# A change to a kernel

A Trainium2 kernel in raw Bass. Each change is traced through the code before it is run; then its result is given, and at the end why.

## The inputs

From the reference program:

~~~python
kernel_name = 'mk_seq_preln_d1_jaxref_r2_746ca2'
~~~

The reference program's inputs, by name, type and shape:

~~~text
L0_attn_x: float32 [8, 1024, 512]
L0_attn_w_qkv: float32 [512, 1536]
L0_attn_wo: float32 [512, 512]
L0_attn_lambda_q1: float32 [32]
L0_attn_lambda_q2: float32 [32]
L0_attn_lambda_k1: float32 [32]
L0_attn_lambda_k2: float32 [32]
L0_attn_norm_w: float32 [16, 32]
L0_ffn_fast_b: float32 [16, 16]
L0_ffn_w_fc: float32 [2048, 512]
L0_ffn_w_proj: float32 [512, 2048]
L0_ffn_u: float32 [2048, 16]
L0_ffn_v: float32 [16, 512]
L0_ffn_gate: float32 []
~~~

## The kernel

This version passes the check below. Parts that the changes do not touch are left out, as marked.

~~~python
import numpy as np
import concourse.bass as bass
from concourse import mybir
from contextlib import ExitStack
F32 = mybir.dt.float32
FR = mybir.dt.float32r
BF16 = mybir.dt.bfloat16
I32 = mybir.dt.int32
ALU = mybir.AluOpType
ACT = mybir.ActivationFunctionType
AX = mybir.AxisListType
B, S, E, H, HD = 8, 1024, 512, 16, 32
HID, RANK = 2048, 16
NP = H // 2
G = 16 * NP
SCALE = float(1.0 / np.sqrt(np.float32(HD)))
# ... lines 17 to 19 left out
NPAIR = B * NP
NSLOT = 16 * NPAIR
NC = 2 * B
# ... lines 23 to 35 left out
def turned(P):
    return min(12 + P // 4 * 4 + (0, 0, 2, 3)[P % 4], 4 * NC)
def turn_at(P, d):
    C, r = P // 4 + 3, P % 4
    if C >= NC or r == 0:
# ... lines 41 to 46 left out
def build(nc, x, wqkv, wo, lq1, lq2, lk1, lk2, norm_w, fast_b, w_fc, w_proj, u, v, gate, out):
# ... lines 48 to 50 left out
    vsc = nc.dram_tensor("v_scratch", [2, NP, 128, 8, 64], F32, kind="Internal").ap()
    out_rows = out.rearrange("b s e -> (b s) e")
    with ExitStack() as top:
        ps = top.enter_context(nc.psum_tensor("ps", [128, 8, 512], F32))
        def sem(name):
            return top.enter_context(nc.semaphore(name))
        def sbuf(ctx, name, shape, dt=F32):
            return ctx.enter_context(nc.sbuf_tensor(name, shape, dt))
        ident = sbuf(top, "ident", [128, 128])
# ... lines 60 to 64 left out
        eps5, eps6, neglam, gatec = small[:, 0:1], small[:, 1:2], small[:, 2:3], small[:, 3:4]
        dt_ = small[:, 8:16]
        g1 = top.enter_context(ExitStack())
        with ExitStack() as al:
# ... lines 69 to 74 left out
            fba = sbuf(al, "fba", [128, 128])
            vrep = sbuf(al, "vrep", [128, E])
# ... lines 77 to 89 left out
        wqh = sbuf(g1, "wqh", [128, 4, 3 * E], FR)
        wql = sbuf(g1, "wql", [128, 4, 3 * E], FR)
        xth = sbuf(g1, "xth", [128, 2, 4, 512], FR)
        xtl = sbuf(g1, "xtl", [128, 2, 4, 512], FR)
        xin = sbuf(g1, "xin", [128, 4, E])
        stg = sbuf(g1, "stg", [128, 2, 2, 512], FR)
        vsg = sbuf(g1, "vsg", [128, 2, E])
        with ExitStack() as al:
# ... lines 98 to 102 left out
            on1 = sbuf(al, "on1", [128, 128])
# ... lines 104 to 114 left out
        pr = sbuf(g1, "pr", [128, NPB, 2, 2, 512])
        acc = sbuf(g1, "acc", [128, 2, 2 * S])
        qst = sbuf(g1, "qst", [128, RING, 2, S], FR)
        kst = sbuf(g1, "kst", [128, RING, 2, S], FR)
        vst = sbuf(g1, "vst", [128, RING, 8, 64])
        woh = sbuf(g1, "woh", [128, 4, E], FR)
        wol = sbuf(g1, "wol", [128, 4, E], FR)
        rl = sbuf(g1, "rl", [128, 2, E])
        ot = sbuf(g1, "ot", [128, E])
        sq = sbuf(g1, "sq", [128, E])
        on = sbuf(g1, "on", [128, E])
# ... lines 126 to 132 stand in the diff
        mh = sbuf(g1, "mh", [32, 2, 128], FR)
        mv = sbuf(g1, "mv", [128, 4, 2])
        st6 = sbuf(g1, "st6", [128, 4, 6])
# ... lines 136 to 141 stand in the diff
        wos = acc[:, 0, :].rearrange("p (k n) -> p k n", k=4)
        s_small, s_x, s_wo, s_xr, s_x2 = (sem(n) for n in ("s_small", "s_x", "s_wo", "s_xr", "s_x2"))
        s_w = [sem(f"s_w{k}") for k in range(4)]
        s_stp = [sem(f"s_stp{k}") for k in range(STG)]
        s_stg = [sem(f"s_stg{k}") for k in range(2)]
        s_vsg = [sem(f"s_vsg{k}") for k in range(2)]
        s_ring = [sem(f"s_ring{k}") for k in range(RING)]
        s_shift = [sem(f"s_shift{k}") for k in range(RING)]
        s_va = [sem(f"s_va{k}") for k in range(RING)]
        s_vb = [sem(f"s_vb{k}") for k in range(RING)]
        s_wf = [sem(f"s_wf{k}") for k in range(2)]
        s_u, s_fb = sem("s_u"), sem("s_fb")
        s_x2l = [sem(f"s_x2l{k}") for k in range(2)]
        s_out = [sem(f"s_out{k}") for k in range(4)]
        s_pool, s_cst, s_wh, s_wl, s_woh, s_wol, s_lame, s_lamv = (
            sem(n) for n in ("s_pool", "s_cst", "s_wh", "s_wl", "s_woh", "s_wol", "s_lame", "s_lamv"))
        s_lnv, s_lna = sem("s_lnv"), sem("s_lna")
        s_xt, s_xth, s_xtl, s_tile, s_qh, s_ql, s_qx, s_v, s_flv, s_flp = (
# ... lines 160 to 168 stand in the diff
        s_yt, s_yh, s_yl, s_zp, s_za, s_zv, s_up, s_rb, s_sb, s_hh, s_hl, s_dn, s_dfin, s_fo, s_res = (
            sem(n) for n in ("s_yt", "s_yh", "s_yl", "s_zp", "s_za", "s_zv", "s_up", "s_rb", "s_sb", "s_hh", "s_hl",
                             "s_dn", "s_dfin", "s_fo", "s_res"))
        def stage(Q):
            return stp[:, Q % STG] if Q < 16 else stg[:, Q % 2]
        def stored(e, Q):
            if Q < 16:
                e.wait_ge(s_stp[Q % STG], 48 * (Q // STG + 1))
# ... lines 177 to 182 left out
        fb4 = fast_b.unsqueeze(1).broadcast_to([RANK, 4, RANK])
        def x_chunk(C):
            return x[C // 2, (C % 2) * 512:(C % 2) * 512 + 512, :].rearrange("(t p) e -> p t e", p=128)
        def wf_part(i, a):
            sc, col = (scf, 4 * i + a) if i < 4 else (scp, i - 4)
            return sc, col, slice(a * 512, a * 512 + 512)
        def gpsimd_program(e):
            e.memset(ident[:], 0.0).then_inc(s_pool, 1)
            e.memset(ind[:], 1.0).then_inc(s_pool, 1)
            e.memset(eps5, 1e-5).then_inc(s_pool, 1)
            e.memset(eps6, 1e-6).then_inc(s_pool, 1)
            e.wait_ge(s_pool, 4)
            e.affine_select(out=ident[:], in_=ident[:], compare_op=ALU.not_equal, fill=1.0, base=0,
                            pattern=[[-1, 128]], channel_multiplier=1).then_inc(s_pool, 1)
            e.affine_select(out=ind[:], in_=ind[:], compare_op=ALU.is_ge, fill=0.0, base=0, pattern=[[-16, 8]],
                            channel_multiplier=1).then_inc(s_pool, 1)
# ... lines 199 to 210 stand in the diff
            e.dma_start(xin[:], x_chunk(C)).then_inc(s_x, 16)
        def sync_store_qk(e, b, c, i):
            m, Q = TILES[i], (2 * b + c) * 8 + i
            sc = (qsc if m < 4 else ksc)[b % 2, m % 4]
            e.wait_ge(s_qh, Q + 1)
            e.wait_ge(s_ql, Q + 1)
            if c == 0 and b >= 2:
                last = (b - 2) * NP + 2 * (m % 4)
# ... lines 219 to 223 left out
        def sync_store_v(e, b, c, st):
            t, V = 4 * c + st, (2 * b + c) * 4 + st
            e.wait_ge(s_v, V + 1)
            if b >= 2 and t in (0, 4):
                last = (b - 1) * NP - 1
                for r in range(RING):
                    e.wait_ge((s_vb if t else s_va)[r], 16 * ((last - 1 + (last - 1 + r) % 2) // 2 + 1))
            e.dma_start(vsc[b % 2, :, :, t, :].rearrange("q p d -> p q d"),
                        vsg[:, V % 2, :].rearrange("p (q d) -> p q d", q=NP)).then_inc(s_vsg[V % 2], 16)
# ... lines 233 to 237 left out
                sync_store_v(e, C // 2, C % 2, i - 8)
        def sync_load_qk(e, P):
            b, q = divmod(P, NP)
            r, tile, s0 = P % RING, q // 2, 4 * (q % 2)
            for m in (tile, tile + 4):
                stored(e, 2 * b * 8 + tile_of(m))
                stored(e, (2 * b + 1) * 8 + tile_of(m))
            if P >= RING:
# ... lines 246 to 252 stand in the diff
                                sc[b % 2, tile, s0 + 2 * hh:s0 + 2 * hh + 2].rearrange("j c d s -> (c d) j s")) \
                        .then_inc(s_ring[r], 16)
        def sync_load_v(e, P, half):
            b, q = divmod(P, NP)
            r, t0 = P % RING, 4 * half
            V = (2 * b + half) * 4 + 3
            e.wait_ge(s_vsg[1], 16 * (V // 2 + 1))
            e.wait_ge(s_vsg[0], 16 * ((V - 1) // 2 + 1))
            if P >= RING:
                e.wait_ge(s_pv, 16 * (P - RING) + 16)
            e.dma_start(vst[:, r, t0:t0 + 4, :], vsc[b % 2, q, :, t0:t0 + 4, :]).then_inc((s_vb if half else s_va)[r], 16)
        def sync_shift(e, P):
            r = P % RING
            e.wait_ge(s_gdve, 34 * (P + 1))
            e.wait_ge(s_flv, 6 * (P // NP + 1))
# ... lines 268 to 281 left out
        def sync_low_rank(e):
            for r in range(2):
                e.wait_ge(s_vsg[r], 16 * 2 * NC)
            e.dma_start(us[:], u.rearrange("(t p) r -> p t r", p=128)).then_inc(s_u, 16)
            e.wait_ge(s_pool, 9)
            for t8 in range(8):
                e.dma_start(fba[16 * t8:16 * t8 + 16, :].rearrange("p (q c) -> p q c", q=4)[:, :, 0:16], fb4) \
                    .then_inc(s_fb, 16)
            for q4 in range(4):
                e.dma_start(vrep[32 * q4:32 * q4 + 16, :], v).then_inc(s_fb, 16)
        def sync_post(e, X, d):
            if not 0 <= X < NPAIR:
                return
            b, p = divmod(X, NP)
            if d == 13:
                if X:
                    e.wait_ge(s_x2, 16 * X)
                e.dma_start(xr[:], x[b].rearrange("(d g) e -> g d e", g=32)[4 * p:4 * p + 4]).then_inc(s_xr, 16)
            if d == 16:
                e.wait_ge(s_x2v, X + 1)
                rows = x2d[b * S:(b + 1) * S, :].rearrange("(d g) e -> g d e", g=32)[4 * p:4 * p + 4]
                e.dma_start(rows, xr[:]).then_inc(s_x2, 16)
# ... lines 304 to 306 left out
        def sync_rows(e, n):
            e.wait_ge(s_x2, 16 * NP * (n // 2 + 1))
# ... lines 309 to 319 left out
        def sync_program(e):
# ... lines 321 to 326 left out
            for i in range(4):
                e.dma_start(nw[32 * i:32 * i + 32, :], nwr[i // 2], allow_slow_non_contiguous=True) \
# ... lines 329 to 340 left out
            for P in range(NPAIR):
                w, more = P // 4, 3 * P + 24 < 24 * B
                for d in range(8):
                    if d == 0 and P + 1 < NPAIR:
                        sync_load_qk(e, P + 1)
                    if d == 6 and P + 1 < NPAIR:
                        sync_shift(e, P + 1)
                    if d in (2, 4, 6) and more:
                        sync_store(e, 3 * P + 24 + d // 2 - 1)
                    if d in (2, 7) and P + 1 < NPAIR:
                        sync_load_v(e, P + 1, d // 7)
                    if d == 7 and P % 4 == 3 and w + 4 < NC:
                        sync_x(e, w + 4)
# ... lines 354 to 360 stand in the diff
                    sync_posts(e, P, d)
            sync_post(e, NPAIR - 3, 16)
            sync_rows(e, 0)
            sync_post(e, NPAIR - 2, 13)
            sync_rows(e, 1)
            sync_post(e, NPAIR - 2, 16)
            sync_post(e, NPAIR - 1, 13)
            sync_post(e, NPAIR - 1, 16)
# ... lines 369 to 378 left out
        def pe_turn(e, C, k, bk):
            e.wait_ge(s_lnv, 16 * (C + 1))
            for st in range(4):
                t = e.transpose(ps[:, bk, st * 128:(st + 1) * 128], xin[:, st, k * 128:(k + 1) * 128], ident[:])
# ... lines 383 to 389 left out
        def pe_tile(e, T, bk, n0, n1):
# ... lines 391 to 393 left out
            for n in range(n0, n1):
                k, part = divmod(n, 3)
                if i == 0 and part == 0:
                    e.wait_ge(s_xtl, 4 * C + k + 1)
# ... lines 398 to 408 left out
        def pe_flag(e, b, n):
            if n == 0:
                e.wait_ge(s_flv, 6 * b + 2)
                if b:
                    e.wait_ge(s_rln, 2 * (b * NP - 1))
                else:
                    e.wait_ge(s_xtl, 12)
# ... lines 416 to 422 left out
        def pe_shift(e, flag, P):
            r, base_pe, base_dve = P % RING, 33 * P, 34 * P
            with e.If(flag > 0):
# ... lines 426 to 430 left out
                for i in range(32):
                    sl, st = i // 8, i % 8
                    rows = slice(64 * (sl // 2), 64 * (sl // 2) + 48)
# ... lines 434 to 440 left out
                e.transpose(ps[:, 0, 0:128], mx[:], ident[:]).then_inc(s_gpe, 1)
# ... lines 442 to 444 left out
        def pe_score(e, P, k, c):
# ... lines 446 to 454 left out
            for hh in range(2):
                rows = slice(64 * hh, 64 * hh + ROWS)
# ... lines 457 to 459 left out
        def pe_pv(e, gg):
# ... lines 461 to 464 left out
                e.wait_ge(s_va[r], 16 * (P // RING + 1))
            if k == 4:
                e.wait_ge(s_vb[r], 16 * (P // RING + 1))
            if t == 0:
                if P:
                    e.wait_ge(s_pt, 2 * (P - 1) + j + 1)
                else:
# ... lines 472 to 481 stand in the diff
                    ins = e.matmul(ps[32 * c4:32 * c4 + 32, 4 + j, :], vst[:, r, t, 32 * hh:32 * hh + 32],
                                   pr[:, sl, c, hh, :], start=(t == 0), stop=(t == 7), skip_group_check=True)
            ins.then_inc(s_pv, 1)
        def pe_sum(e, X, j):
            e.wait_ge(s_add, n_add(X, j, 7))
            bk = sum_bank(X, j)
            if bk == 3:
                e.wait_ge(s_exp, 2 * NSLOT)
            elif j == 0:
                e.wait_ge(s_rln, 2 * X)
                e.wait_ge(s_flv, 6 * min((X + 1) // NP + 1, B) - 1)
            else:
                e.wait_ge(s_rln, 2 * X + 1)
                if X >= 2:
                    e.wait_ge(s_x2v, X - 1)
            for hh in range(2):
                for c in range(2):
                    c4 = 2 * hh + c
                    t = e.matmul(ps[32 * c4:32 * c4 + 32, bk, :], ones[:], acc[:, j, (2 * c + hh) * 512:(2 * c + hh + 1) * 512],
                                 start=True, stop=True, skip_group_check=True)
            t.then_inc(s_sum, 1)
        def pe_post(e, X, d):
# ... lines 504 to 524 stand in the diff
                    e.wait_ge(s_otl, X + 1)
                    e.wait_ge(s_rln, 2 * X + 5 if X < NPAIR - 2 else 2 * NPAIR - (X == NPAIR - 2))
                    e.wait_ge(s_wol, 1)
                    if X == NPAIR - 1:
                        e.wait_ge(s_yl, 4)
                    if X:
                        e.wait_ge(s_x2v, X)
                for kk in range(2 * d - 28, 2 * d - 26):
                    for i, (o_, w_) in enumerate(((oth, woh), (oth, wol), (otl, woh))):
                        t = e.matmul(ps[:, 7, :], o_[:, kk, :], w_[:, kk, :], start=(kk == 0 and i == 0),
                                     stop=(kk == 3 and i == 2))
                if d == 15:
                    t.then_inc(s_owo, 1)
        def pe_posts(e, P, d):
            for a in range(3, 0, -1):
                pe_post(e, P - a, 8 * (a - 1) + d)
        def pe_up(e, n, i):
            bf, uu = n % 2, n * 16 + i
            bk = 4 + uu % 2
# ... lines 544 to 553 stand in the diff
            for k in range(4):
                for y_ in (yh, yl):
                    e.matmul(ps[:, bk, :], tT[:, k, i * 128:(i + 1) * 128], y_[:, bf, k, :], start=(m == 0), stop=False)
                    m += 1
            if i == 0:
                e.wait_ge(s_za, 2 * (n + 1))
                e.wait_ge(s_zv, 2 * (n + 1))
            e.matmul(ps[:, bk, :], w2s[:, i * 128:(i + 1) * 128], zt[:, bf, :], start=False, stop=True) \
# ... lines 562 to 580 left out
        def pe_turn_rows(e, n, k):
# ... lines 582 to 589 left out
            else:
                e.wait_ge(s_tt, 32)
                e.wait_ge(s_rln, 2 * NPAIR)
            for st in range(4):
                t = e.transpose(ps[:, bk, st * 128:(st + 1) * 128], xn[:, st, k * 128:(k + 1) * 128], ident[:])
# ... lines 595 to 605 left out
        def pe_ternary(e, i, m):
# ... lines 607 to 612 left out
            for k in range(4):
                t = e.transpose(ps[:, 6, k * 128:(k + 1) * 128], tt[:, (4 * m + k) * 128:(4 * m + k + 1) * 128], ident[:])
            t.then_inc(s_ttr, 1)
        def pe_low_rank_factors(e):
            e.wait_ge(s_exp, 2 * NSLOT)
            e.wait_ge(s_w2v, 1)
            for g in range(2):
                t = e.transpose(ps[:, 1, g * 128:(g + 1) * 128], us[:, 8 * g:8 * g + 8, :].rearrange("p t r -> p (t r)"),
                                ident[:])
            t.then_inc(s_w2p, 1)
            e.wait_ge(s_fb, 16 * 12)
            for k in range(4):
                t = e.transpose(ps[:, 0, k * 128:(k + 1) * 128], vrep[:, k * 128:(k + 1) * 128], ident[:])
            t.then_inc(s_w2p, 1)
        def pe_low_rank_weights(e, n):
            bk = 2 + n % 2
            e.wait_ge(s_w2v, 2 if n < 2 else n + 1)
            if n == 1:
                e.wait_ge(s_rln, 2 * NPAIR)
# ... lines 632 to 636 left out
        def pe_row_scales(e):
            e.wait_ge(s_pool, 10)
            e.wait_ge(s_prow, 1)
            e.wait_ge(s_w2v, 2)
            e.matmul(ps[:, 1, :], on1[:], dg[:].rearrange("p a n -> p (a n)"), start=True, stop=True) \
                .then_inc(s_w2p, 1)
        def tensor_program(e):
            e.wait_ge(s_pool, 7)
            for k in range(4):
                pe_turn(e, 0, k, k)
            for T in range(24):
# ... lines 648 to 650 left out
                else:
                    e.wait_ge(s_xtl, T + 1)
                pe_tile(e, T, T % 4, 0, 12)
                if 6 <= i < 10:
                    k = i - 6
                    if C:
                        e.wait_ge(s_xtl, 4 * C + k + 1)
# ... lines 658 to 663 left out
            for P in range(NPAIR):
                q = P % NP
                for d in range(8):
# ... lines 667 to 680 left out
                    if d in PIECES and 3 * P + 24 < 24 * B:
                        a, n0, n1 = PIECES[d]
                        T = 24 + 3 * P + a
                        if n0 == 0:
                            if T > 24:
                                tile_read(e, T - 1)
                            else:
                                e.wait_ge(s_xtl, 12)
                        pe_tile(e, T, 6, n0, n1)
                    if q == NP - 1 and P + 1 < NPAIR:
                        if d in (2, 3):
                            pe_flag(e, P // NP + 1, d - 2)
                        if d == 4:
                            flag = load_flag(e, P // NP + 1)
                    if turn_at(P, d):
                        e.wait_ge(s_pt, 2 * P + (1 if d == 6 else 0))
                        pe_turn(e, *turn_at(P, d))
                    pe_posts(e, P, d)
                    if last and d >= 6:
                        pe_ternary(e, P - (NPAIR - NP), d - 6)
                    if last and d < 2 and P > NPAIR - NP:
                        pe_ternary(e, P - (NPAIR - NP) - 1, d + 2)
# ... lines 703 to 712 left out
            pe_post(e, NPAIR - 2, 14)
            pe_post(e, NPAIR - 2, 15)
            pe_low_rank_factors(e)
            pe_sum(e, NPAIR - 1, 1)
            pe_low_rank_weights(e, 0)
            pe_low_rank_weights(e, 1)
            pe_row_scales(e)
            pe_post(e, NPAIR - 1, 3)
            pe_low_rank_weights(e, 2)
# ... lines 722 to 728 stand in the diff
                    pe_up(e, n, i)
                    if i:
                        pe_down(e, n, i - 1)
                    elif n:
                        pe_down(e, n - 1, 15)
                    if n == 0 and i == 1:
                        pe_post(e, NPAIR - 1, 14)
                        pe_post(e, NPAIR - 1, 15)
# ... lines 737 to 742 left out
        def act_ln(e, C, mv_, ln_, rs_):
            e.wait_ge(s_lnv, 16 * C + 8)
            e.activation(ln_[:, 0:4], mv_[:, :, 1], ACT.Ln, bias=eps5).then_inc(s_lna, 1)
            e.wait_ge(s_lna, 2 * C + 1)
            e.activation(rs_[:, 0:4], ln_[:, 0:4], ACT.Exp, scale=-0.5).then_inc(s_lna, 1)
        def act_turn(e, C, k, bk):
# ... lines 749 to 751 left out
            e.activation(xth[:, C % 2, k, :], ps[:, bk, :], ACT.Copy).then_inc(s_xth, 1)
        def act_tile(e, T, bk):
            C, i = divmod(T, 12)
            e.wait_ge(s_tile, T + 1)
            if i < 8:
# ... lines 757 to 766 left out
                e.activation(stage(Q)[:, 0, :], ps[:, bk, :], ACT.Copy).then_inc(s_qh, 1)
            else:
                V = 4 * C + i - 8
                if V >= 2:
                    e.wait_ge(s_vsg[V % 2], 16 * (V // 2))
                e.activation(vsg[:, V % 2, :], ps[:, bk, :], ACT.Copy, scale=TINY).then_inc(s_v, 1)
        def act_exp(e, P, k, c):
# ... lines 774 to 785 left out
            e.activation(pr[:, sl, c, :, :], ps[:, 2 * c:2 * c + 2, :], ACT.Exp, scale=SCALE).then_inc(s_exp, 1)
        def act_sum_ln(e, X, j):
            e.wait_ge(s_sum, 2 * X + j + 1)
            if X:
                e.wait_ge(s_ot, X)
            e.activation(rl[:, j, :], ps[:, sum_bank(X, j), :], ACT.Ln, scale=TINY).then_inc(s_rln, 1)
        def act_sum_exp(e, X, j):
            e.wait_ge(s_rln, 2 * X + j + 1)
            e.activation(rl[:, j, :], rl[:, j, :], ACT.Exp, scale=-1.0).then_inc(s_rex, 1)
        def act_post(e, X, d, half):
            if not 0 <= X < NPAIR:
                return
# ... lines 798 to 819 stand in the diff
        def act_magnitudes(e, i, a):
            e.wait_ge(s_wf[i % 2], 16 * (i // 2 + 1))
            if i:
                e.wait_ge(s_tern, 4 * i)
            cs = wf_part(i, a)[2]
            total = scf[:, 3, 4 * i + a:4 * i + a + 1] if i < 4 else scq[:, i - 4, a:a + 1]
            e.activation(ta[:, cs], wf[:, i % 2, cs], ACT.Abs, accum_out=total).then_inc(s_abs, 1)
        def act_ternary(e, i, m):
            u4 = 4 * i + m
            e.wait_ge(s_ttr, u4 + 1)
            if u4 == 0:
                e.wait_ge(s_xtl, 4 * NC)
            if u4 == 16:
                stored(e, 8 * NC - 1)
                stored(e, 8 * NC - 2)
            dst = tT[:, :, u4 * 128:(u4 + 1) * 128] if i < 4 else tP[:, 4 * m:4 * m + 4, (i - 4) * 128:(i - 3) * 128]
            e.activation(dst, ps[:, 6, :].rearrange("p (k n) -> p k n", k=4), ACT.Copy).then_inc(s_tt, 1)
        def act_turn_rows(e, n, k):
# ... lines 838 to 840 left out
            e.activation(yh[:, n % 2, k, :], ps[:, 6 + k % 2, :], ACT.Copy).then_inc(s_yh, 1)
        def act_low_rank(e, n):
# ... lines 843 to 845 left out
            e.activation(zt[0:64, n % 2, :], ps[0:64, 6, :], ACT.Copy).then_inc(s_za, 1)
            if n:
                e.wait_ge(s_zv, 2 * n)
            e.activation(zq[64:96, :], ps[64:96, 6, :], ACT.Copy).then_inc(s_za, 1)
        def scalar_program(e):
            e.preload_act_table_set("natural_log_exp_and_others")
            for k in range(4):
                e.wait_ge(s_w[k], 16)
                e.activation(wqh[:, k, :], wst[:, k, :], ACT.Copy).then_inc(s_wh, 1)
            e.wait_ge(s_lamv, 4)
            e.activation(dt_[:, 2:4], dt_[:, 0:2], ACT.Exp).then_inc(s_lame, 1)
            e.wait_ge(s_pool, 4)
# ... lines 858 to 860 left out
            for T in range(24):
# ... lines 862 to 867 left out
                if T == 20:
                    e.wait_ge(s_wo, 16)
                    e.activation(woh[:], wos, ACT.Copy).then_inc(s_woh, 1)
            for P in range(NPAIR):
                w, more = P // 4, 3 * P + 24 < 24 * B
                tile = P - (NPAIR - NP)
                for d in range(8):
# ... lines 875 to 881 left out
                    if P % 4 == 0 and d == 6 and w + 3 < NC:
# ... lines 883 to 887 left out
                        act_tile(e, 24 + 3 * P + d // 2, 6)
                    if turn_at(P, d):
                        act_turn(e, *turn_at(P, d))
                    if d in (2, 3) and tile >= 0:
                        act_magnitudes(e, tile, 2 * d - 3)
                    act_posts(e, P, d, 1)
                    if d >= 6 and tile >= 0:
                        act_ternary(e, tile, d - 6)
                    if d < 2 and tile >= 1:
                        act_ternary(e, tile - 1, d + 2)
                    act_exp(e, P, k + 1, 1)
            act_ternary(e, 7, 2)
            act_ternary(e, 7, 3)
            act_post(e, NPAIR - 1, 1, 0)
            e.wait_ge(s_w2p, 2)
            e.wait_ge(s_tern, 32)
            e.wait_ge(s_ttr, 32)
            vps = ps[:, 0, :].rearrange("p (k n) -> p k n", k=4)
            e.activation(vth[:, :, 0:96], vps[:, :, 0:96], ACT.Copy)
            e.activation(vtl[:, :, 96:128], vps[:, :, 96:128], ACT.Copy).then_inc(s_vta, 1)
# ... lines 908 to 922 stand in the diff
                    e.wait_ge(s_up, uu + 1)
                    if uu >= 2:
                        e.wait_ge(s_sb, uu - 1)
                    e.activation(rb[:, uu % 2, :], ps[:, 4 + uu % 2, :], ACT.Relu, scale=scf[:, 0, i:i + 1]) \
                        .then_inc(s_rb, 1)
                    e.wait_ge(s_sb, uu + 1)
                    if uu >= 3:
                        wait_down(e, uu - 3)
                    e.activation(hh_[:, uu % 3, :], sb2[:, uu % 2, :], ACT.Copy).then_inc(s_hh, 1)
# ... lines 932 to 950 left out
        def dve_newton(e, C, mv_, ln_, rs_):
            h, g = ln_[:, 8:12], ln_[:, 16:20]
            e.wait_ge(s_lna, 2 * C + 2)
            e.tensor_tensor(h, rs_[:, 0:4], rs_[:, 0:4], ALU.mult).then_inc(s_lnv, 1)
            e.wait_ge(s_lnv, 16 * C + 8)
            e.tensor_scalar(g, mv_[:, :, 1], 1e-5, -0.5, ALU.add, ALU.mult).then_inc(s_lnv, 1)
            e.wait_ge(s_lnv, 16 * C + 10)
            e.tensor_tensor(h, h, g, ALU.mult).then_inc(s_lnv, 1)
            e.wait_ge(s_lnv, 16 * C + 11)
            e.scalar_tensor_tensor(out=rs_[:, 8:12], in0=h, scalar=1.5, in1=rs_[:, 0:4], op0=ALU.add, op1=ALU.mult) \
                .then_inc(s_lnv, 1)
        def dve_apply(e, C, i, xin_, xout_, mv_, rs_):
            e.wait_ge(s_lnv, 16 * C + 12)
            e.tensor_scalar(xout_[:, i, :], xin_[:, i, :], mv_[:, i, 0:1], rs_[:, 8 + i:9 + i], ALU.subtract, ALU.mult) \
# ... lines 965 to 985 left out
        def dve_turn(e, C, k, bk):
            e.wait_ge(s_xth, 4 * C + k + 1)
            e.tensor_tensor(xtl[:, C % 2, k, :], ps[:, bk, :], xth[:, C % 2, k, :], ALU.subtract).then_inc(s_xtl, 1)
        def dve_low(e, T, bk):
            C, i = divmod(T, 12)
            if i < 8:
                Q = C * 8 + i
                e.wait_ge(s_qh, Q + 1)
                e.tensor_tensor(stage(Q)[:, 1, :], ps[:, bk, :], stage(Q)[:, 0, :], ALU.subtract).then_inc(s_ql, 1)
        def dve_bound(e, T):
            C, i = divmod(T, 12)
            if i < 8:
# ... lines 998 to 1001 left out
                e.tensor_reduce(nmx[:, col:col + 1], stage(Q)[:, 0, :], AX.X, ALU.max, apply_absolute_value=True) \
                    .then_inc(s_qx, 1)
        def dve_flag(e, b, n):
            if n == 0:
# ... lines 1006 to 1010 left out
                e.tensor_tensor(nmx[:, 24:28], nmx[:, 16:20], nmx[:, 20:24], ALU.mult).then_inc(s_flv, 1)
            if n == 1:
# ... lines 1013 to 1015 left out
                e.tensor_reduce(nfl[:, 4:5], nfl[:, 0:4], AX.X, ALU.max).then_inc(s_flv, 1)
            if n == 2:
                e.wait_ge(s_flp, 2 * b + 2)
                e.tensor_copy(fl[:], ps[0:1, 7, 8:9]).then_inc(s_flv, 1)
                if b:
                    e.wait_ge(s_shift[1], 64 * (b * NP // 2))
                e.memset(mh[:].bitcast(F32), 0.0).then_inc(s_flv, 1)
        def dve_shift(e, flag, P):
            base_pe, base_dve = 33 * P, 34 * P
            with e.If(flag > 0):
                e.wait_ge(s_flv, 6 * (P // NP + 1))
                if P:
                    e.wait_ge(s_shift[(P - 1) % 2], 64 * ((P - 1) // 2 + 1))
                for i in range(32):
                    e.wait_ge(s_gpe, base_pe + i + 1)
                    e.tensor_reduce(mx[:, i:i + 1], ps[:, 2 * (i % 2):2 * (i % 2) + 2, :], AX.XY, ALU.max) \
                        .then_inc(s_gdve, 1)
                e.wait_ge(s_gpe, base_pe + 33)
                e.tensor_scalar(mh[:, 0, :], ps[0:32, 0, 0:128], -1.0, None, ALU.mult).then_inc(s_gdve, 1)
                e.wait_ge(s_gdve, base_dve + 33)
                e.scalar_tensor_tensor(out=mh[:, 1, :], in0=ps[0:32, 0, 0:128], scalar=-1.0, in1=mh[:, 0, :], op0=ALU.mult,
                                       op1=ALU.subtract).then_inc(s_gdve, 1)
            with e.Else():
                e.sem_inc(s_gdve, 34)
        def dve_add(e, P, k):
# ... lines 1041 to 1046 left out
            if t == 1:
                if P:
                    e.wait_ge(s_sum, 2 * (P - 1) + j + 1)
# ... lines 1050 to 1053 left out
                e.wait_ge(s_add, n_add(P, j, t - 1))
                old = acc[:, j, :]
            e.tensor_tensor(acc[:, j, :], old, new, ALU.add).then_inc(s_add, 1)
        def dve_post(e, X, d, half):
            if not 0 <= X < NPAIR:
                return
            p = X % NP
            if d == 1 and half == 0:
# ... lines 1062 to 1089 stand in the diff
        def dve_sum(e, X):
            e.wait_ge(s_rex, 2 * X + 1)
            e.wait_ge(s_pv, 16 * X + 8)
            e.tensor_tensor(rl[:, 0, :], ps[:, 4, :], rl[:, 0, :], ALU.mult).then_inc(s_pt, 1)
        def n_scale(i):
            return 7 * i + max(i - 4, 0)
        def dve_ternary_scale(e, i):
            fc, c = i < 4, n_scale(i)
            sc, c0, n = (scf, 4 * i, 4) if fc else (scp, i - 4, 1)
            cols = slice(c0, c0 + n)
            e.wait_ge(s_abs, 4 * i + 4)
            if not fc:
                e.tensor_reduce(scp[:, 3, cols], scq[:, i - 4, :], AX.X, ALU.add).then_inc(s_scl, 1)
                c += 1
                e.wait_ge(s_scl, c)
            e.tensor_scalar(sc[:, 0, cols], sc[:, 3, cols], 1.0 / (512 if fc else 2048), 1e-5, ALU.mult, ALU.max) \
                .then_inc(s_scl, 1)
            e.wait_ge(s_scl, c + 1)
            e.tensor_scalar(sc[:, 1, cols], sc[:, 0, cols], 0.5, None, ALU.mult).then_inc(s_scl, 1)
            e.tensor_scalar(sc[:, 2, cols], sc[:, 0, cols], -0.5, None, ALU.mult).then_inc(s_scl, 1)
# ... lines 1110 to 1113 left out
        def dve_ternary(e, i, a):
# ... lines 1115 to 1118 left out
            e.scalar_tensor_tensor(out=tt[:, cs], in0=wf[:, i % 2, cs], scalar=sc[:, 1, col:col + 1], in1=ta[:, cs],
                                   op0=ALU.is_gt, op1=ALU.subtract).then_inc(s_tern, 1)
        def dve_low_rank_u(e):
# ... lines 1122 to 1125 left out
            e.tensor_scalar(scf[:, 2, :], scf[:, 1, :], gatec, None, ALU.mult).then_inc(s_lru, 1)
            e.wait_ge(s_lru, 2)
            e.wait_ge(s_u, 16)
            for t in range(16):
                ins = e.tensor_scalar(us[:, t, :], us[:, t, :], scf[:, 2, t:t + 1], None, ALU.mult)
            ins.then_inc(s_w2v, 1)
        def dve_low_rank_weights(e, n):
            e.wait_ge(s_w2a, n + 1)
# ... lines 1134 to 1147 stand in the diff
            for i in range(2):
                e.tensor_tensor(lam[:, 2 * i, :], lam[:, 2 * i, :], lam[:, 2 * i + 1, :], ALU.mult).then_inc(s_lamv, 1)
            e.wait_ge(s_lamv, 2)
            for i in range(2):
                e.tensor_reduce(dt_[:, i:i + 1], lam[:, 2 * i, :], AX.X, ALU.add).then_inc(s_lamv, 1)
            e.tensor_scalar(nw[:], nw[:], 1.0 - LAMBDA_INIT, None, ALU.mult).then_inc(s_lamv, 1)
            for k in range(4):
                e.wait_ge(s_wh, k + 1)
                e.tensor_tensor(wql[:, k, :], wst[:, k, :], wqh[:, k, :], ALU.subtract).then_inc(s_wl, 1)
            e.wait_ge(s_lame, 1)
            e.tensor_tensor(dt_[:, 4:5], dt_[:, 3:4], dt_[:, 2:3], ALU.subtract).then_inc(s_lamv, 1)
            e.wait_ge(s_lamv, 6)
            e.tensor_scalar(neglam, dt_[:, 4:5], -LAMBDA_INIT, None, ALU.add).then_inc(s_lamv, 1)
            for n in range(6, 11):
                dve_ln_step(e, 0, n)
            e.wait_ge(s_lamv, 7)
# ... lines 1164 to 1180 left out
            e.tensor_tensor(wol[:], wos, woh[:], ALU.subtract).then_inc(s_wol, 1)
# ... lines 1182 to 1186 left out
            for P in range(NPAIR):
                w, q, more = P // 4, P % NP, 3 * P + 24 < 24 * B
                for d in range(8):
                    for half in range(2):
                        if half == 1 and turn_at(P, d):
                            dve_turn(e, *turn_at(P, d))
                        if d == 5 and half == 0:
                            dve_sum(e, P)
                        dve_posts(e, P, d, half)
                        if d in (1, 3, 5) and half == 1 and more:
                            dve_low(e, 24 + 3 * P + d // 2, 6)
                        if (d, half) in ((2, 1), (4, 0), (6, 0)) and more:
                            dve_bound(e, 24 + 3 * P + d // 2 - 1)
                        if P % 4 < 2 and w + 3 < NC:
                            for n in (rest if P % 4 else steps).get((d, half), ()):
                                dve_ln_step(e, w + 3, n)
                        if q == NP - 1 and P + 1 < NPAIR and (d, half) in ((1, 1), (2, 1), (3, 1)):
                            dve_flag(e, P // NP + 1, d - 1)
                        tile = P - (NPAIR - NP)
                        if tile >= 0 and (d, half) == (4, 0):
                            dve_ternary_scale(e, tile)
                        if tile >= 0 and (d, half) in ((5, 1), (6, 0)):
                            for a in range(2):
                                dve_ternary(e, tile, 2 * (d - 5) + a)
                        if tile == 6 and (d, half) == (0, 0):
                            dve_low_rank_u(e)
                        dve_add(e, P, 2 * d + half)
                        if q == NP - 1 and P + 1 < NPAIR and (d, half) == (4, 0):
                            flag = load_flag(e, P // NP + 1)
                        if P + 1 < NPAIR and (d, half) == (5, 0):
                            dve_shift(e, flag, P + 1)
            dve_post(e, NPAIR - 3, 16, 0)
            e.wait_ge(s_fb, 16 * 12)
            e.wait_ge(s_pv, NSLOT)
            for t8 in range(8):
                e.tensor_scalar(fbm[:, t8, :], fba[:], ind[:, t8:t8 + 1], None, ALU.mult)
            e.wait_ge(s_w2p, 1)
            e.wait_ge(s_sum, 2 * NPAIR)
            e.tensor_copy(ut[:].rearrange("p g n -> p (g n)"), ps[:, 1, 0:256]).then_inc(s_w2v, 1)
            for n in range(4):
                ins = e.tensor_scalar(dg[:, n, :], ident[:], scp[:, 0, n:n + 1], None, ALU.mult)
            ins.then_inc(s_prow, 1)
            dve_post(e, NPAIR - 1, 1, 0)
            dve_post(e, NPAIR - 2, 16, 0)
            e.wait_ge(s_vta, 1)
            low = slice(96, 128)
            e.tensor_tensor(vth[:, :, low], ps[:, 0, :].rearrange("p (k n) -> p k n", k=4)[:, :, low], vtl[:, :, low],
                            ALU.subtract).then_inc(s_vtv, 2)
            dve_low_rank_weights(e, 0)
            dve_low_rank_weights(e, 1)
            e.wait_ge(s_w2p, 5)
            e.tensor_copy(prow[:], ps[:, 1, :]).then_inc(s_prow, 1)
            for n in range(5):
# ... lines 1240 to 1252 stand in the diff
                    e.wait_ge(s_rb, uu + 1)
                    if uu >= 2:
                        e.wait_ge(s_hh, uu - 1)
                    e.tensor_tensor(sb2[:, uu % 2, :], rb[:, uu % 2, :], rb[:, uu % 2, :], ALU.mult).then_inc(s_sb, 1)
                    e.wait_ge(s_hh, uu + 1)
                    e.tensor_tensor(hl_[:, uu % 3, :], sb2[:, uu % 2, :], hh_[:, uu % 3, :], ALU.subtract) \
                        .then_inc(s_hl, 1)
                    if n == 0 and i == 2:
                        dve_post(e, NPAIR - 1, 16, 0)
# ... lines 1262 to 1267 left out
                    if n + 1 < NB2:
# ... lines 1269 to 1271 left out
                        if 10 <= i < 14:
                            dve_turn_rows(e, n + 1, i - 10)
# ... lines 1274 to 1279 left out
        def dve_turn_rows(e, n, k):
            e.wait_ge(s_yh, 4 * n + k + 1)
            e.tensor_tensor(yl[:, n % 2, k, :], ps[:, 6 + k % 2, :], yh[:, n % 2, k, :], ALU.subtract).then_inc(s_yl, 1)
        def dve_low_rank(e, n):
            e.wait_ge(s_za, 2 * (n + 1))
            e.tensor_tensor(zt[64:96, n % 2, :], ps[64:96, 6, :], zq[64:96, :], ALU.subtract).then_inc(s_zv, 1)
            e.tensor_copy(zt[96:128, n % 2, :], ps[96:128, 6, :]).then_inc(s_zv, 1)
        def dve_finish(e, n, rt):
# ... lines 1288 to 1290 left out
            else:
                e.wait_ge(s_owo, NPAIR)
            e.tensor_tensor(fo[:, rt, :], ps[:, rt, :], prow[:], ALU.mult).then_inc(s_fo, 1)
        def dve_residual(e, n, rt):
            e.wait_ge(s_fo, 4 * n + rt + 1)
            e.tensor_tensor(fo[:, rt, :], fo[:, rt, :], x2[:, n % 2, rt, :], ALU.add).then_inc(s_res, 1)
# ... lines 1297 to 1324 left out
~~~

## The check

Each version is built for the chip and then run in the instruction-level simulator with its race detector on. The run must end, and the outputs must be finite and agree with the reference within bounds. A version can fail by a data race, a semaphore race, a deadlock, NaN or inf, wrong values, a read of memory that it has not written, or a refusal by the build. The simulator fills memory that was never written with NaN and refuses most reads of bytes that still belong to an earlier tile.

## Change 1, to the kernel above

~~~diff
--- before.py
+++ after.py
@@ -126,7 +126,6 @@
         oth = sbuf(g1, "oth", [128, 4, 128], FR)
         otl = sbuf(g1, "otl", [128, 4, 128], FR)
         xr = sbuf(g1, "xr", [128, E])
-        blk = sbuf(g1, "blk", [128, 128])
         ones = sbuf(g1, "ones", [128, 32])
         nw = sbuf(g1, "nw", [128, NP])
         mx = sbuf(g1, "mx", [128, 128])
@@ -136,6 +135,7 @@
         rs = sbuf(g1, "rs", [128, 16])
         ln_t = sbuf(g1, "ln_t", [128, 24])
         nmx = sbuf(g1, "nmx", [128, 28])
+        ms = sbuf(g1, "ms", [128, 3, 16])
         nfl = sbuf(g1, "nfl", [8, 8])
         fl = sbuf(g1, "fl", [1, 1], I32)
         lam = on[:, 0:4 * HD].rearrange("p (a d) -> p a d", a=4)
@@ -160,9 +160,9 @@
             sem(n) for n in ("s_xt", "s_xth", "s_xtl", "s_tile", "s_qh", "s_ql", "s_qx", "s_v", "s_flv", "s_flp"))
         s_sc, s_exp, s_add, s_pv, s_gpe, s_gdve = (
             sem(n) for n in ("s_sc", "s_exp", "s_add", "s_pv", "s_gpe", "s_gdve"))
-        s_sum, s_rln, s_rex, s_pt, s_ot, s_osq, s_rms, s_rmln, s_rmex, s_on, s_tr, s_oth, s_otl, s_owo, s_x2v = (
-            sem(n) for n in ("s_sum", "s_rln", "s_rex", "s_pt", "s_ot", "s_osq", "s_rms", "s_rmln", "s_rmex", "s_on",
-                             "s_tr", "s_oth", "s_otl", "s_owo", "s_x2v"))
+        s_sum, s_rln, s_rex, s_pt, s_ot, s_tr, s_raw, s_osq, s_ssq, s_rmln, s_rmex, s_on, s_oth, s_otl, s_owo, s_x2v = (
+            sem(n) for n in ("s_sum", "s_rln", "s_rex", "s_pt", "s_ot", "s_tr", "s_raw", "s_osq", "s_ssq", "s_rmln",
+                             "s_rmex", "s_on", "s_oth", "s_otl", "s_owo", "s_x2v"))
         s_scl, s_lru = sem("s_scl"), sem("s_lru")
         s_abs, s_tern, s_ttr, s_tt, s_w2p, s_w2a, s_w2v, s_vta, s_vtv, s_prow = (
             sem(n) for n in ("s_abs", "s_tern", "s_ttr", "s_tt", "s_w2p", "s_w2a", "s_w2v", "s_vta", "s_vtv", "s_prow"))
@@ -199,12 +199,19 @@
             e.wait_ge(s_pool, 6)
             e.affine_select(out=ind[:], in_=ind[:], compare_op=ALU.is_ge, fill=0.0, base=15, pattern=[[16, 8]],
                             channel_multiplier=-1).then_inc(s_pool, 1)
-            for r in range(2):
-                e.wait_ge(s_vsg[r], 16 * 2 * NC)
-            e.memset(fba[:], 0.0).then_inc(s_pool, 1)
-            e.memset(vrep[:], 0.0).then_inc(s_pool, 1)
-            e.wait_ge(s_sum, 2 * NPAIR)
-            e.memset(on1[:], 1.0).then_inc(s_pool, 1)
+            for X in range(NPAIR):
+                if X == NPAIR - NP:
+                    for r in range(2):
+                        e.wait_ge(s_vsg[r], 16 * 2 * NC)
+                    e.memset(fba[:], 0.0).then_inc(s_pool, 1)
+                    e.memset(vrep[:], 0.0).then_inc(s_pool, 1)
+                if X == NPAIR - 1:
+                    e.wait_ge(s_sum, 2 * NPAIR)
+                    e.memset(on1[:], 1.0).then_inc(s_pool, 1)
+                e.wait_ge(s_raw, X + 1)
+                if X:
+                    e.wait_ge(s_ssq, X)
+                e.tensor_tensor(sq[:], on[:], on[:], ALU.mult).then_inc(s_osq, 1)
         def sync_x(e, C):
             if C:
                 e.wait_ge(s_xt, 4 * C)
@@ -246,7 +253,7 @@
                 e.wait_ge(s_sc, n_half(16 * (P - RING) + 15, 1))
                 e.wait_ge(s_shift[r], 64 * (P // RING))
             else:
-                e.wait_ge(s_cst, 5)
+                e.wait_ge(s_cst, 4)
             for dst, sc in ((qst, qsc), (kst, ksc)):
                 for hh in range(2):
                     e.dma_start(dst[64 * hh:64 * hh + 48, r, :, :].bitcast(F32),
@@ -354,7 +361,7 @@
                     if d == 7 and P == NPAIR - NP - 1:
                         sync_weights(e, 0)
                         sync_weights(e, 1)
-                    if d == 1 and P == NPAIR - NP:
+                    if d == 1 and P == NPAIR - NP + 1:
                         sync_low_rank(e)
                     if d == 7 and NPAIR - NP <= P < NPAIR - 2:
                         sync_weights(e, P - (NPAIR - NP) + 2)
@@ -472,10 +479,8 @@
                     e.wait_ge(s_xtl, 12)
                 if j == 0:
                     e.wait_ge(s_xtl, turned(P))
-                    if P >= 2:
-                        e.wait_ge(s_otl, P - 1)
                 elif P:
-                    e.wait_ge(s_rmln, P)
+                    e.wait_ge(s_raw, P)
             for hh in range(2):
                 for c in range(2):
                     c4 = 2 * hh + c
@@ -504,21 +509,10 @@
             if not 0 <= X < NPAIR:
                 return
             if d == 3:
-                e.wait_ge(s_osq, X + 1)
-                e.wait_ge(s_pt, 2 * X + 2)
+                e.wait_ge(s_ot, X + 1)
                 e.wait_ge(s_xtl, min(turned(X + 1) + (X % 4 == 0), 4 * NC))
-                for n in range(2):
-                    c = slice(n * 256, n * 256 + 256)
-                    t = e.matmul(ps[:, 5, c], blk[:], sq[:, c], start=(n == 0), stop=True, skip_group_check=True)
-                t.then_inc(s_rms, 1)
-            if d == 7:
-                e.wait_ge(s_on, X + 1)
-                e.wait_ge(s_pt, min(2 * X + 3, 2 * NPAIR))
-                e.wait_ge(s_xtl, turned(X + 2))
-                if X:
-                    e.wait_ge(s_otl, X)
                 for kk in range(4):
-                    t = e.transpose(ps[:, 4, kk * 128:(kk + 1) * 128], on[:, kk * 128:(kk + 1) * 128], ident[:])
+                    t = e.transpose(ps[:, 5, kk * 128:(kk + 1) * 128], ot[:, kk * 128:(kk + 1) * 128], ident[:])
                 t.then_inc(s_tr, 1)
             if d in (14, 15):
                 if d == 14:
@@ -544,10 +538,10 @@
             if uu >= 2:
                 e.wait_ge(s_rb, uu - 1)
             elif uu == 0:
-                e.wait_ge(s_otl, NPAIR)
+                e.wait_ge(s_pt, 2 * NPAIR - 1)
                 e.wait_ge(s_w2v, 6)
             else:
-                e.wait_ge(s_rmln, NPAIR)
+                e.wait_ge(s_raw, NPAIR)
             if i == 0:
                 e.wait_ge(s_yl, 4 * (n + 1))
             m = 0
@@ -722,7 +716,6 @@
             pe_low_rank_weights(e, 3)
             for k in range(4):
                 pe_turn_rows(e, 0, k)
-            pe_post(e, NPAIR - 1, 7)
             pe_low_rank(e, 0)
             for n in range(NB2):
                 for i in range(16):
@@ -798,22 +791,25 @@
             if d == 1 and half == 0:
                 act_sum_ln(e, X, 1)
                 act_sum_exp(e, X, 1)
-            if d == 2 and half == 0:
-                e.wait_ge(s_ot, X + 1)
+            if d == 4 and half == 0:
+                e.wait_ge(s_tr, X + 1)
+                if X:
+                    e.wait_ge(s_otl, X)
+                else:
+                    e.wait_ge(s_lamv, 7)
+                e.activation(on[:], ps[:, 5, :], ACT.Copy).then_inc(s_raw, 1)
+            if d == 6 and half == 1:
+                e.wait_ge(s_ssq, X + 1)
+                e.activation(ms[:, 1, :], ms[:, 0, :], ACT.Ln, bias=eps6, scale=1.0 / HD).then_inc(s_rmln, 1)
+                e.wait_ge(s_rmln, X + 1)
                 if X:
                     e.wait_ge(s_on, X)
-                e.activation(sq[:], ot[:], ACT.Square).then_inc(s_osq, 1)
-            if d == 4 and half == 0:
-                e.wait_ge(s_rms, X + 1)
-                e.activation(sq[:], ps[:, 5, :], ACT.Ln, bias=eps6, scale=1.0 / HD).then_inc(s_rmln, 1)
-            if d == 4 and half == 1:
-                e.wait_ge(s_rmln, X + 1)
-                e.activation(sq[:], sq[:], ACT.Exp, scale=-0.5).then_inc(s_rmex, 1)
-            if d == 7 and half == 1:
-                e.wait_ge(s_tr, X + 1)
+                e.activation(ms[:, 2, :], ms[:, 1, :], ACT.Exp, scale=-0.5).then_inc(s_rmex, 1)
+            if d == 8 and half == 1:
+                e.wait_ge(s_on, X + 1)
                 if X:
                     e.wait_ge(s_owo, X)
-                e.activation(oth[:], ps[:, 4, :].rearrange("p (k n) -> p k n", k=4), ACT.Copy).then_inc(s_oth, 1)
+                e.activation(oth[:], on[:].rearrange("p (k n) -> p k n", k=4), ACT.Copy).then_inc(s_oth, 1)
         def act_posts(e, P, d, half):
             for a in range(3, 0, -1):
                 act_post(e, P - a, 8 * (a - 1) + d, half)
@@ -908,15 +904,13 @@
             for n in range(4):
                 e.wait_ge(s_w2p, (3, 4, 6, 7)[n])
                 e.activation(w2s[:, n * 512:(n + 1) * 512], ps[:, 2 + n % 2, :], ACT.Copy).then_inc(s_w2a, 1)
-                if n == 1:
-                    act_post(e, NPAIR - 1, 2, 0)
             act_post(e, NPAIR - 1, 4, 0)
-            act_post(e, NPAIR - 1, 4, 1)
             act_ln(e, 2 * B, mv2, ln2, rs2)
             for k in range(4):
                 act_turn_rows(e, 0, k)
-            act_post(e, NPAIR - 1, 7, 1)
+            act_post(e, NPAIR - 1, 6, 1)
             act_low_rank(e, 0)
+            act_post(e, NPAIR - 1, 8, 1)
             for n in range(NB2):
                 for i in range(16):
                     uu = n * 16 + i
@@ -1062,28 +1056,31 @@
                 e.wait_ge(s_rex, 2 * X + 2)
                 e.wait_ge(s_pv, 16 * X + 16)
                 if X:
-                    e.wait_ge(s_osq, X)
-                    e.wait_ge(s_on, X)
+                    e.wait_ge(s_tr, X)
                 e.scalar_tensor_tensor(out=ot[:], in0=ps[:, 5, :], scalar=neglam, in1=rl[:, 1, :], op0=ALU.mult,
                                        op1=ALU.mult).then_inc(s_pt, 1)
                 e.wait_ge(s_pt, 2 * X + 2)
                 e.tensor_tensor(ot[:], ot[:], rl[:, 0, :], ALU.add).then_inc(s_ot, 1)
-            if d == 4 and half == 1:
+            if d == 5 and half == 1:
+                e.wait_ge(s_osq, X + 1)
+                if X:
+                    e.wait_ge(s_rmln, X)
+                e.tensor_reduce(ms[:, 0, :], sq[:].rearrange("p (g d) -> p g d", d=HD), AX.X, ALU.add) \
+                    .then_inc(s_ssq, 1)
+            if d == 7 and half == 1:
                 e.wait_ge(s_rmex, X + 1)
-                if X:
-                    e.wait_ge(s_tr, X)
-                else:
-                    e.wait_ge(s_lamv, 7)
-                e.scalar_tensor_tensor(out=on[:], in0=ot[:], scalar=nw[:, p:p + 1], in1=sq[:], op0=ALU.mult,
-                                       op1=ALU.mult).then_inc(s_on, 1)
-            if d == 7 and half == 1:
+                heads = on[:].rearrange("p (g d) -> p g d", d=HD)
+                e.tensor_tensor(heads, heads, ms[:, 2, :].unsqueeze(2).broadcast_to([128, 16, HD]), ALU.mult) \
+                    .then_inc(s_on, 1)
+            if d == 9 and half == 1:
                 e.wait_ge(s_oth, X + 1)
-                e.tensor_tensor(otl[:], ps[:, 4, :].rearrange("p (k n) -> p k n", k=4), oth[:], ALU.subtract) \
+                e.tensor_tensor(otl[:], on[:].rearrange("p (k n) -> p k n", k=4), oth[:], ALU.subtract) \
                     .then_inc(s_otl, 1)
             if d == 16 and half == 0:
                 e.wait_ge(s_owo, X + 1)
                 e.wait_ge(s_xr, 16 * (X + 1))
-                e.tensor_tensor(xr[:], ps[:, 7, :], xr[:], ALU.add).then_inc(s_x2v, 1)
+                e.scalar_tensor_tensor(out=xr[:], in0=ps[:, 7, :], scalar=nw[:, p:p + 1], in1=xr[:], op0=ALU.mult,
+                                       op1=ALU.add).then_inc(s_x2v, 1)
         def dve_posts(e, P, d, half):
             for a in range(3, 0, -1):
                 dve_post(e, P - a, 8 * (a - 1) + d, half)
@@ -1134,14 +1131,10 @@
             rw, cols = slice(32, 64), slice(n * 512, (n + 1) * 512)
             e.tensor_tensor(w2s[rw, cols], ps[rw, 2 + n % 2, :], w2s[rw, cols], ALU.subtract).then_inc(s_w2v, 1)
         def vector_program(e):
-            e.memset(blk[:], 0.0).then_inc(s_cst, 1)
             e.memset(ones[:], 1.0).then_inc(s_cst, 1)
             e.memset(mx[:], 0.0).then_inc(s_cst, 1)
             for hh in range(2):
                 e.memset(kst[64 * hh + 32:64 * hh + 64, :, :, :].bitcast(F32), 1.0).then_inc(s_cst, 1)
-            e.wait_ge(s_cst, 1)
-            for i in range(4):
-                e.memset(blk[32 * i:32 * i + 32, 32 * i:32 * i + 32], 1.0).then_inc(s_cst, 1)
             for n in range(5):
                 dve_ln_step(e, 0, n)
             e.wait_ge(s_small, 16 * 9)
@@ -1240,13 +1233,16 @@
                 dve_ln_step(e, 2 * B, n)
             dve_low_rank_weights(e, 2)
             dve_low_rank_weights(e, 3)
-            dve_post(e, NPAIR - 1, 4, 1)
             for n in range(6, 11):
                 dve_ln_step(e, 2 * B, n)
-            for k in range(4):
-                dve_turn_rows(e, 0, k)
+            dve_turn_rows(e, 0, 0)
+            dve_turn_rows(e, 0, 1)
+            dve_post(e, NPAIR - 1, 5, 1)
+            dve_turn_rows(e, 0, 2)
+            dve_turn_rows(e, 0, 3)
             dve_post(e, NPAIR - 1, 7, 1)
             dve_low_rank(e, 0)
+            dve_post(e, NPAIR - 1, 9, 1)
             for n in range(NB2):
                 for i in range(16):
                     uu = n * 16 + i
~~~

### Trace

1. Hunks in order.
   - `blk` is removed (512 B per partition) and `ms` [128,3,16] added (192 B).
   - Semaphores: `s_rms` goes, `s_raw` and `s_ssq` come.
   - The gpsimd program gets a loop over X that squares `on` into `sq`, with the old memsets inside it.
   - `s_cst` threshold goes from 5 to 4. `sync_low_rank` moves one P later.
   - `pe_pv` waits change. `pe_post` d=3 transposes `ot` into bank 5; d=7 is gone.
   - `pe_up` waits change, and the tail loses `pe_post(…,7)`.
   - ACT: copy of bank 5 to `on`, Ln/Exp on `ms`, `oth` from `on`.
   - DVE: reduce `sq` to `ms[0]`, in-place scale of `on`, `otl` from `on`, and `nw` applied at `xr`.
   - Both tails are reordered.

2. `s_cst`: `ones` (1), `mx` (2), two `kst` memsets (3, 4). The total is now 4 and the wait in `sync_load_qk` is 4, so all must be done. Earlier there were 1+1+1+2+4=9 increments. Other waiters on `s_cst` may stand in omitted lines; the printed ones agree.

3. Algebra. `ot` rows are partitions 32*c4+d, with columns being 512 sequence positions (4 q × 128 g-values, or similar). The old norm used `blk` to sum over each 32-partition block per column. After transposing each 128-column block kk, partition is the column within the block and free index is kk*128+32*c4+d. Groups of 32 along the free axis give 4×4=16 groups, each one head vector. `ms` has 16 columns. The reduce over `(g d)`, d=32, gives sums of squares; Ln uses scale 1/HD and bias `eps6`. The in-place multiply broadcasts per group. This matches.

4. `nw` moved from `on` to the projection output: is that the same factor? Old: `nw[:, p:p+1]` multiplies partition 32*c4+d of `ot`, column p = X % NP. It is loaded by `nw[32*i:32*i+32, :]` from `nwr[i // 2]`, so it depends on i//2 and p and, within 32 rows, on the partition's row r. In the old code `on` is transposed, so `oth[:, kk, :]` has partition = old column, free = old partition 32*c4+d. The matmul `ps[:, 7, :] = oth[:,kk,:].T @ woh[:,kk,:]` contracts over old columns, with output partition = old partition. A per-partition scale on the lhsT free index is therefore a scale on the output row, independent of kk. Output row m = 32*c4+d has factor `nw[m, p]`. The new line scales `ps[:,7,:]` by `nw[:,p:p+1]` on the same m. It is equal. The output rows `(d g) -> g d` with g=4p.. also fit.

5. Does `oth` hold the same layout? Old: `ps[:,4,:]` with block kk the transpose; new: `on` holds the same layout, viewed `(k n)`. Equal.

6. FR rounding: `oth` = Copy of `on`, `otl` = `on - oth`. The same split.

7. `on` lifetime, X on one ring. ACT copy (d=4,0) writes `on` after `s_tr` X+1 and `s_otl` X (DVE finished reading `on` for X-1). The ACT `oth` read of X-1 precedes `otl` through `s_oth`. Pool's read of `on` for X-1 precedes `s_osq`→`s_ssq`→`s_rmln`→`s_rmex`→`s_on`→`s_oth`→`s_otl`. Closed. DVE's in-place write after `s_rmex` X+1: that chain passes through `s_ssq`, hence `s_osq` X+1. Closed by `e.wait_ge(s_rmex, X + 1)`.

8. `on` is also `lam` (`lam = on[:, 0:4*HD]`). The first ACT write waits `s_lamv` 7 for X=0; the reduce of lam is increments 3 and 4, well before. Closed.

9. `sq`: Pool write waits `s_ssq` X for DVE's read of X-1. DVE reads after `s_osq` X+1. Pool self write-after-write is covered by that. Whether `sq` is aliased elsewhere is in omitted lines; the old program used it up to X=63 anyway.

10. `ms`. `ms[0]` is written by DVE after `s_rmln` X, which says the Ln of X-1 has read it. `ms[1]` is written by Ln X; the earlier reader is Exp X-1, whose `s_rmex` X precedes DVE's `s_on` X. At the Ln of X, only `s_ssq` X+1 has been waited. Is Exp X-1 known done? `s_ssq` X+1 follows `s_osq` X+1, then Pool's `s_raw` X+1, issued after ACT's `s_otl` X, which follows `s_on` X and `s_rmex` X. Closed. `ms[2]` written by Exp after `s_on` X, the reader. Closed.

11. Bank 5. `pe_post` d=3 waits `s_ot` X+1; `s_ot` follows `s_pt` 2X+2, the last read of bank 5. Other writers of bank 5 in the loop over P: `pe_pv` j=1 with `s_raw` P; `pe_turn` through `turned`. The wait `s_xtl` turned(X+1)+(X%4==0) is retained. The d=3 transpose of X happens in iteration P=X+1, before PV j=1 (t==0) of P=X+1, as the rms matmul did. PV needs `s_raw` X+1, made by ACT in slot d=4 of iteration X+1, the former `s_rmln` site. The turn at `d` 6 uses `s_pt`; turn banks are in omitted lines. If a turn uses bank 5 for d before PV j=1, it waits `s_pt` 2P+0, the read of P-1's bank 5, and previously also relied on order. `turn_at`'s d's are left out; the line `min(turned(X + 1) + (X % 4 == 0), 4*NC)` makes the transpose wait for a turn placed before d=3 in bank 5. Closed by that wait.

12. Bank 4. PV j=0 for P formerly waited `s_otl` P-1 because the old transpose used bank 4. Now its users in the loop over P are PV j=0, `dve_sum` (`s_pt` 2P-1) and turns (`s_xtl` turned(P)). PV j=0 waits `s_pt` 2(P-1)+1. Closed. The old d=7 transpose also waited `s_xtl` turned(X+2); nobody in bank 4 now needs it.

13. `pe_turn` waits `s_pt` 2P+(1 if d==6): for d=6 bank 4 with `dve_sum` of P done. For the other d's (0..5) in bank 5, `s_pt` 2P covers X=P-1's bank-5 read. Must the turn be ordered against the transpose of X=P-1 in bank 5 and ACT's copy? A turn before d=3 precedes the transpose on PE, and the transpose waits `s_xtl`. A turn after would formerly have overlapped the same rms span. The cycle is unchanged.

14. `ot`: DVE rewrites after `s_tr` X, the PE reads. The `rl` write waits `s_ot`. Closed.

15. `oth`/`otl`: ACT waits `s_owo` X. `otl` follows `s_oth` X+1. `pe_post` d=14 waits `s_otl` X+1; the other d=14 line `s_rln` 2X+5 stands. Bank 7 is unaffected. `otl` now at d=9, half 1 of X, before d=14. Fine.

16. Deadlock, steady state. ACT order per iteration P: d=4 X=P-1 raw; d=6 half 1 Ln/Exp of X=P-1; d=0 half 1 of P+1 (d=8) the `oth` of X=P-1. DVE: d=5 reduce, d=7 scale, then d=1 half 1 of P+1 `otl`. `raw` of X at d=4 needs `s_otl` X, which DVE makes at d=1 of the same iteration. ACT Ln needs `s_ssq` at DVE d=5, which needs Pool, which needs raw at ACT d=4. Scale at DVE d=7 needs ACT d=6. No reversal.

17. Pool head of queue. X = NPAIR-NP = 56 waits `s_vsg` for all 32 V-stores each: V stores occur by P about 56 (24B=192 tiles, 3P+24<192 → P<56). These are issued at P≤55 before `sync_low_rank`. Pool at X=56 runs in iteration 57. `sync_low_rank` at P=57, d=1 waits `s_pool` 9 (7+2), made by Pool at X=56 after Pool finishes X=55, in iteration 56. No cycle. `s_fb` is consumed late. Sync at P=57 d=1 depends on Pool X=55, which depends on DVE `s_ssq` 55. Closed.

18. At X=63 Pool waits `s_sum` 2*64, then memsets `on1`, then `s_raw` 64. 18 (continued). PE reaches `pe_row_scales` (`s_pool` 10) after its sums, and Pool needs only X=62 squared by then, with `s_raw` 63 made at P=63, d=4. No block here.

19. The last trips. `act_posts` and `dve_posts` call post(P-a, 8*(a-1)+d). At P=63, a=1 gives X=62 with d=0..7; a=2 gives X=61 with d=8..15. X=62 with d=8 or 9 would need P=64, which the loop lacks. Formerly `oth`/`otl` sat at d=7 and were reached in the loop for X=62. Now they sit at d=8 (ACT) and d=9 (DVE). Question: does a tail call supply them?
   - ACT after the loop: `act_ternary(e, 7, 2)`, `act_ternary(e, 7, 3)`, `act_post(e, NPAIR - 1, 1, 0)`, then `e.wait_ge(s_w2p, 2)` and the `vth`/`vtl` copies, then posts of NPAIR-1 only. These lines are contiguous; no `act_post(e, NPAIR - 2, 8, 1)` is among them.
   - DVE after the loop: `dve_post(e, NPAIR - 3, 16, 0)`, …, `dve_post(e, NPAIR - 1, 1, 0)`, `dve_post(e, NPAIR - 2, 16, 0)`. No d=9 for NPAIR-2.

20. Consequence. `s_otl` gets one increment per X. X=0..61 give 62. PE's tail runs `pe_post(e, NPAIR - 2, 14)`, which waits `e.wait_ge(s_otl, X + 1)` = 63. The next possible increment is `dve_post(e, NPAIR - 1, 9, 1)`, late in DVE's tail. DVE stops before that at `e.wait_ge(s_w2p, 1)`, made by `pe_low_rank_factors`, which PE issues after the blocked post. ACT stops at `e.wait_ge(s_w2p, 2)` likewise. PE, ACT and DVE wait on each other.

21. Could an unprinted line help? The omitted PE lines before `pe_post(e, NPAIR - 2, 14)` are PE code and cannot do the ACT copy or the DVE subtraction. The stretches of ACT and DVE up to their blocking waits are printed without gaps.

22. Weighing. The data chains of steps 7–14 close, and the algebra of steps 3–4 holds. The missing drain of X=62 is certain on every schedule, so the forecast is a hang with PE at `s_otl` ≥ 63.

Verdict before the run: it deadlocks (chance of passing: 3 in 100).

### Result

The version deadlocked.

~~~text
DeadlockException: Deadlock detected!
simulate(): machine quiescent with 6 timeline(s) still parked — deadlock:
  Core 0: PE waits for DVE, DVE waits for PE.
  The program has branches, so an instruction said to be still to come may never run.
  Core 0: PE is stuck at I-23991 (EventSemaphore, just before kernel.py:528): s_otl (Sem178) is 62 and must be >= 63. DVE I-50311 (TensorTensor, kernel.py:1077) would add 1, but comes 43 instructions after I-50238, where DVE is stuck.
  Core 0: DVE is stuck at I-50238 (EventSemaphore, just before kernel.py:1218): s_w2p (Sem187) is 0 and must be >= 1. PE I-24008 (Matmult, kernel.py:614) would add 1, but comes 16 instructions after I-23991, where PE is stuck; 6 more instructions would add to it.
  Core 0: PL is stuck at I-52734 (Memset, kernel.py:210): s_sum (Sem165) is 127 and must be >= 128. PE I-24019 (Matmult, kernel.py:505) would add 1, but comes 25 instructions after I-23991, where PE is stuck.
  Core 0: SP is stuck at I-55555 (DMACopy, kernel.py:310): s_x2v (Sem180) is 62 and must be >= 63. DVE I-50252 (TensorScalarPtr, kernel.py:1082) would add 1, but comes 10 instructions after I-50238, where DVE is stuck; 1 more instruction would add to it.
  Core 0: ACT is stuck at I-38174 (EventSemaphore, just before kernel.py:784): s_sum (Sem165) is 127 and must be >= 128. PE I-24019 (Matmult, kernel.py:505) would add 1, but comes 25 instructions after I-23991, where PE is stuck.
~~~

## Trying a fix

Steps 19 and 20 found it. The message agrees: PE holds at `s_otl` 62 of 63, and DVE's next increment is 43 instructions behind its wait for `s_w2p`. ACT and Pool lack `s_sum` 128, which PE would supply later. Pair 62 needs both calls, `d` 8 on ACT and 9 on DVE, ahead of those waits.

~~~diff
--- before.py
+++ after.py
@@ -895,4 +895,5 @@
             act_ternary(e, 7, 2)
             act_ternary(e, 7, 3)
+            act_post(e, NPAIR - 2, 8, 1)
             act_post(e, NPAIR - 1, 1, 0)
             e.wait_ge(s_w2p, 2)
@@ -1210,4 +1211,5 @@
                             dve_shift(e, flag, P + 1)
             dve_post(e, NPAIR - 3, 16, 0)
+            dve_post(e, NPAIR - 2, 9, 1)
             e.wait_ge(s_fb, 16 * 12)
             e.wait_ge(s_pv, NSLOT)
~~~

ACT's copy needs `s_on` 63 and `s_owo` 62, both produced within the loops; DVE's subtraction then brings `s_otl` to 63 and frees PE. Pair 63 already has its calls, so `s_otl` ends at 64. No space or new semaphore is added. The remaining risk is a fault that the hang hid: `on`, `sq` and `nw` now live later in the tail, and left-out tiles may share their bytes. That keeps the chance below certainty. Chance of passing: 77 in 100.

The patched version passed the check.

The pass confirms that the two calls complete pair 62 and that no second fault stops the simulated run; the patched version was not run on a chip. The patch cures the fault: it adds the missing work and keeps the whole change, with no wait beyond those of the stages themselves. Neither hunk was run alone. The forecast's possible byte sharing was a guess at left-out tiles, and the run found no fault there.

## Why change 1 failed

Before the change both stages stood at post step 7, so X = 62 reached them at P = 63, the last trip, and the tails owed that pair neither. Steps 8 and 9 would need P = 64. The rule comes from the code: a wait needs enough increments that can still be reached. The Trainium skill on debugging hangs names unsatisfiable semaphore waits as a cause, so a chip would hang too (not run).

The trace in hindsight. The forecast was right; step 19 decided it, and step 20's count of 62 against 63 matches the message. Step 20 has a false part: "ACT stops at `e.wait_ge(s_w2p, 2)` likewise." ACT stops earlier, in `act_post(e, NPAIR - 1, 1, 0)`: `act_sum_ln` waits for `s_sum` 2·63+1+1 = 128 and finds 127. The step's last sentence, "PE, ACT and DVE wait on each other," is therefore too wide: the cycle proper is PE and DVE; ACT is parked behind PE. Steps 11 and 13 rest partly on the left-out turn lines. The patched version keeps the other rewiring, so the simulator found no fault in those doubts; the chip is not settled by that.

To carry over. When a stage in a software pipeline written as shifted steps moves past the loop's last step for an item, list each of the last items and check that the tail of each engine that runs the moved stage issues it before any wait that depends on it.
